# A change to a kernel

A Trainium2 kernel in Tile for eight cores. Each change is traced through the code before it is run; then its result is given, and at the end why.

## The inputs

From the reference program:

~~~python
kernel_name = 'mk_xattn_ffn_d1_seqx_r4_635667'
~~~

The reference program's inputs, by name, type and shape, before any split over the cores:

~~~text
x: bfloat16 [2, 1024, 256]
ctx_1024: bfloat16 [2, 64, 256]
L0_xattn_Wq: bfloat16 [256, 256]
L0_xattn_bq: bfloat16 [256]
L0_xattn_Wk: bfloat16 [256, 256]
L0_xattn_bk: bfloat16 [256]
L0_xattn_Wv: bfloat16 [256, 256]
L0_xattn_bv: bfloat16 [256]
L0_ffn_Wq: bfloat16 [256, 512]
L0_ffn_Wkv: bfloat16 [256, 1024]
L0_ffn_Ws: bfloat16 [256, 8]
L0_ffn_Wo: bfloat16 [8, 64, 256]
L0_ffn_bo: bfloat16 [8, 256]
~~~

## The kernel

This version passes the check below.

~~~python
import numpy as np
import concourse.bass as bass
from concourse import mybir
from concourse.libnrt import PhysicalAddress
from concourse.masks import make_identity
from concourse.replica_groups import (
    get_dma_mask_from_physical,
    logical_to_physical_core_id,
)
AF = mybir.ActivationFunctionType
ALU = mybir.AluOpType
AX = mybir.AxisListType
BF = mybir.dt.bfloat16
F32 = mybir.dt.float32
POOL = mybir.EngineType.Pool
SP = mybir.EngineType.SP
ENGINES = [mybir.EngineType.PE, mybir.EngineType.Activation, mybir.EngineType.DVE, POOL, SP]
EPS = 1e-5
LOW, HIGH = 1e-25, 1e30
SUMS = 8 * 256
CHIP = [list(range(8))]
PAIRS = 4
VC = 260
def input_shard_spec():
    return {
        "x": ("core_a", ("core_b", "hbm"), None),
        "ctx_1024": ("core_a", None, None),
    }
def _place(arm):
    rank = arm.logical % 8
    base = arm.logical - rank
    return rank, [logical_to_physical_core_id(base + q, arm.node_id_4) for q in range(8)]
class _InOrder:
    def __init__(self, tc, engine):
        self._tc, self._engine = tc, engine
    def __getattr__(self, name):
        call = getattr(self._engine, name)
        return lambda *a, **k: self._tc.keep_in_program_order(call(*a, **k))
def kernel(tc, ins, outs):
    nc = tc.nc
    pe, act, dve, pool = (_InOrder(tc, e) for e in (nc.tensor, nc.scalar, nc.vector, nc.gpsimd))
    out = outs[0]
    with (
        tc.sbuf_pool(name="const", bufs=1) as cp,
        tc.sbuf_pool(name="pt", bufs=4) as ptp,
        tc.psum_pool(name="ps", bufs=1) as pp,
    ):
        def sb(shape, name, dt=BF):
            return cp.tile(shape, dt, name=name)
        ctx = sb([64, 256], "ctx")
        x_sb = sb([128, 2, 256], "x_sb")
        wq = sb([128, 2, 256], "wq")
        wk = sb([128, 2, 256], "wk")
        wv = sb([128, 2, 256], "wv")
        bq = sb([128, 2], "bq")
        bv = sb([1, 256], "bv")
        wqf = sb([128, 2, 512], "wqf")
        wkvf = sb([128, 2, 1024], "wkvf")
        ws = sb([128, 2, 8], "ws")
        wo = sb([128, 4, 256], "wo")
        bo = sb([128, 256], "bo")
        pool.memset(bo[:], 0.0)
        for dst, src in (
            (wk, ins["L0_xattn_Wk"][:, :].rearrange("(k p) c -> p k c", p=128)),
            (ctx, ins["ctx_1024"][0]),
            (x_sb, ins["x"][0].rearrange("(p j) c -> p j c", j=2)),
            (wq, ins["L0_xattn_Wq"][:, :].rearrange("(k p) c -> p k c", p=128)),
            (wv, ins["L0_xattn_Wv"][:, :].rearrange("(k p) c -> p k c", p=128)),
            (bq, ins["L0_xattn_bq"][:].rearrange("(k p) -> p k", p=128)),
            (bv, ins["L0_xattn_bv"][:].unsqueeze(0)),
            (wkvf, ins["L0_ffn_Wkv"][:, :].rearrange("(k p) d -> p k d", p=128)),
            (wqf, ins["L0_ffn_Wq"][:, :].rearrange("(k p) d -> p k d", p=128)),
            (ws, ins["L0_ffn_Ws"][:, :].rearrange("(k p) h -> p k h", p=128)),
            (wo, ins["L0_ffn_Wo"][:, :, :].flatten().rearrange("(g p e) -> p g e", p=128, e=256)),
            (bo[0:8], ins["L0_ffn_bo"][:, :]),
        ):
            nc.sync.dma_start(out=dst if isinstance(dst, bass.AP) else dst[:], in_=src)
        eps = sb([128, 1], "eps", F32)
        dve.memset(eps[:], EPS)
        warm = sb([128, 1], "warm")
        act.preload_act_table_set("natural_log_exp_and_others")
        act.activation(warm[:], eps[:], AF.Ln)
        ones = sb([128, 128], "ones")
        dve.memset(ones[:], 1.0)
        ident = sb([128, 128], "ident")
        make_identity(nc, ident[:])
        qT = [sb([128, PAIRS, 128], f"qT{j}") for j in range(2)]
        ko = [sb([128, PAIRS, 128], f"ko{j}") for j in range(2)]
        vo = [sb([128, 2 * VC], f"vo{j}") for j in range(2)]
        kr = [sb([128, 3, PAIRS * 128], f"kr{j}") for j in range(2)]
        vr = [sb([128, 3, 2 * VC], f"vr{j}") for j in range(2)]
        for j in range(2):
            pool.memset(vo[j][:].rearrange("p (b e) -> p b e", e=65)[:, :, 64:65], 1.0)
        every = [sb([128, 8, 256], f"every{j}") for j in range(2)]
        again = [sb([128, 8, 256], f"again{j}") for j in range(2)]
        n_own = sb([1, 16], "n_own", F32)
        n_all = sb([1, 8, 16], "n_all", F32)
        pool.memset(n_own[:], 0.0)
        identf = sb([128, 128], "identf", F32)
        pool.tensor_copy(identf[:], ident[:])
        def ps_s(shape, name, dt=F32):
            return pp.tile(shape, dt, name=name, tag="s", bufs=2)
        def ps_a(i, shape, name, dt=F32):
            return pp.tile(shape, dt, name=name, tag=f"a{i}")
        def ptr(out_ap, in_ap, n=128):
            pe.transpose(out_ap, in_ap, ident[:n, :n])
        def keep_warm(dump, n):
            for _ in range(n):
                pe.matmul(dump, ones[:], ones[:], start=True, stop=True, skip_group_check=True)
        kc_ps = ps_a(3, [128, 512], "kc_ps")
        keep_warm(kc_ps[:, 384:512], 18)
        wkT = sb([128, 2, 256], "wkT")
        wkT_ps = [ps_a(c, [128, 256], f"wkT_ps{c}", BF) for c in range(2)]
        for c in range(2):
            for k in range(2):
                ptr(wkT_ps[c][:, k * 128:(k + 1) * 128], wk[:, k, c * 128:(c + 1) * 128])
        ctxT_ps = ps_a(2, [128, 2, 64], "ctxT_ps", BF)
        for c in range(2):
            ptr(ctxT_ps[:, c], ctx[:, c * 128:(c + 1) * 128], 64)
        act.copy(wkT[:, 0], wkT_ps[0][:])
        dve.tensor_copy(wkT[:, 1], wkT_ps[1][:])
        ctxT = sb([128, 2, 64], "ctxT")
        dve.tensor_copy(ctxT[:], ctxT_ps[:])
        xT_ps = ps_s([128, 2, 256], "xT_ps", BF)
        xT = sb([128, 2, 256], "xT")
        def turn_x(j):
            cols = slice(j * 128, (j + 1) * 128)
            for c in range(2):
                ptr(xT_ps[:, c, cols], x_sb[:, j, c * 128:(c + 1) * 128])
        keep_warm(kc_ps[:, 384:512], 2)
        turn_x(0)
        wqs = sb([128, 2], "wqs", F32)
        wqsb = sb([128, 2, 2], "wqsb")
        junk = sb([128, 256], "junk")
        for k in range(2):
            act.activation(junk[:], wq[:, k], AF.Copy, accum_out=wqs[:, k:k + 1])
        pool.tensor_copy(wqsb[:, 0], wqs[:])
        pool.tensor_tensor(wqsb[:, 1], wqs[:], wqsb[:, 0], op=ALU.subtract)
        st = [sb([128, 6], f"st{i}", F32) for i in range(4)]
        mv = sb([128, 4, 2], "mv", F32)
        rst = [sb([128, n], f"rs{i}", F32) for i, n in enumerate((2, 1, 1))]
        rs = [rst[0][:, 0:1], rst[0][:, 1:2], rst[1][:], rst[2][:]]
        def inverse_std(t, i, n):
            act.activation(t, mv[:, i:i + n, 1], AF.Ln, bias=eps[:])
            act.activation(t, t, AF.Exp, scale=-0.5)
        for j in range(2):
            dve.bn_stats(st[j][:], x_sb[:, j])
        kcv = kc_ps[:, 0:128].rearrange("p (m s) -> p m s", m=2)
        for m in range(2):
            for k in range(2):
                pe.matmul(kcv[:, m], wkT[:, k, m * 128:(m + 1) * 128], ctxT[:, k], start=(k == 0), stop=(k == 1))
        kc = sb([128, 2, 2, 64], "kc")
        dve.tensor_copy(kc[:, 0], kcv)
        for j in range(2):
            dve.bn_aggr(mv[:, j], st[j][:])
        dve.tensor_tensor(kc[:, 1], kcv, kc[:, 0], op=ALU.subtract)
        turn_x(1)
        act.copy(xT[:], xT_ps[:])
        inverse_std(rst[0][:], 0, 2)
        wvT_ps = ps_s([128, 2, 256], "wvT_ps", BF)
        for k in range(2):
            for c in range(2):
                ptr(wvT_ps[:, c, k * 128:(k + 1) * 128], wv[:, k, c * 128:(c + 1) * 128])
        wvT = sb([128, 2, 256], "wvT")
        m_ps = ps_a(0, [128, 2, 64], "m_ps")
        for half in range(2):
            for m in range(2):
                for k in range(2):
                    pe.matmul(m_ps[:, m], wq[:, k, m * 128:(m + 1) * 128], kc[:, half, k], start=(half + m + k == 0), stop=(half + k == 2), skip_group_check=True)
        bqk_ps = ps_a(1, [128, 2, 64], "bqk_ps")
        for half in range(2):
            for k in range(2):
                pe.matmul(bqk_ps[:, 0], bq[:, k:k + 1].to_broadcast([128, 128]), kc[:, half, k], start=(half + k == 0), stop=(half + k == 2), skip_group_check=True)
        for a, b in ((0, 0), (1, 0), (0, 1)):
            for k in range(2):
                pe.matmul(bqk_ps[:, 1], wqsb[:, a, k:k + 1].to_broadcast([128, 128]), kc[:, b, k], start=False, stop=(b + k == 2), skip_group_check=True)
        m_sb = sb([128, 2, 2, 64], "m_sb")
        dve.tensor_copy(m_sb[:, 0], m_ps[:])
        dve.tensor_tensor(m_sb[:, 1], m_ps[:], m_sb[:, 0], op=ALU.subtract)
        bqk = sb([128, 64], "bqk", F32)
        act.copy(bqk[:], bqk_ps[:, 0])
        act.copy(wvT[:], wvT_ps[:])
        nm = sb([128, 2], "nm", F32)
        t0 = sb([128, 2, 64], "t0", F32)
        dve.scalar_tensor_tensor(nm[:], mv[:, 0:2, 0], -1.0, rst[0][:], op0=ALU.mult, op1=ALU.mult)
        for j in range(2):
            dve.scalar_tensor_tensor(t0[:, j], bqk_ps[:, 1], nm[:, j:j + 1], bqk[:], op0=ALU.mult, op1=ALU.add)
        vc_ps = ps_a(2, [128, 512], "vc_ps")
        vc = sb([64, 2, 256], "vc")
        t1 = sb([128, 2, 64], "t1", F32)
        nmax = sb([128, 2], "nmax", F32)
        pc = sb([128, 2, 64], "pc")
        pcs = sb([128, 2], "pcs", F32)
        pcr = sb([128, 2], "pcr", F32)
        pcT = sb([64, 2, 128], "pcT")
        x1 = sb([128, 2, 256], "x1", F32)
        x1b = sb([128, 2, 2, 256], "x1b")
        h2 = sb([128, 2, 256], "h2")
        h2T = [sb([128, 2, 128], f"h2T{j}") for j in range(2)]
        mu2 = [mv[:, 2 + j, 0:1] for j in range(2)]
        sc_ps = [ps_a(3 - 3 * j, [128, 64], f"sc_ps{j}") for j in range(2)]
        for j in range(2):
            for half in range(2):
                for k in range(2):
                    pe.matmul(sc_ps[j][:], xT[:, k, j * 128:(j + 1) * 128], m_sb[:, half, k], start=(half + k == 0), stop=(half + k == 2))
        for k in range(2):
            pe.matmul(vc_ps[:64, 0:256], ctxT[:, k], wvT[:, k], start=(k == 0), stop=False)
        pe.matmul(vc_ps[:64, 0:256], ones[0:1, 0:64], bv[:], start=False, stop=True)
        for j in range(2):
            dve.scalar_tensor_tensor(t1[:, j], sc_ps[j][:], rs[j], t0[:, j], op0=ALU.mult, op1=ALU.add)
            dve.tensor_reduce(nmax[:, j:j + 1], t1[:, j], axis=AX.X, op=ALU.max, negate=True)
            act.activation(pc[:, j], t1[:, j], AF.Exp, bias=nmax[:, j:j + 1], accum_out=pcs[:, j:j + 1])
            if j == 0:
                act.copy(vc[:, 0], vc_ps[:64, 0:256])
        dump = ps_a(1, [128, 512], "dump")
        wsm_ps = dump[:, 128:136]
        for k in range(2):
            pe.matmul(wsm_ps, ones[:], ws[:, k], start=(k == 0), stop=(k == 1))
        wsf = sb([128, 2, 8], "wsf", F32)
        keep_warm(dump[:, 384:512], 8)
        pcT_ps = [dump[0:64, 0:64].bitcast(BF), ps_s([64, 128], "pcT_ps1", BF)[:]]
        for j in range(2):
            ptr(pcT_ps[j], pc[:, j])
        dve.tensor_copy(pcT[:, 0], pcT_ps[0])
        dve.tensor_tensor(vc[:, 1], vc_ps[:64, 0:256], vc[:, 0], op=ALU.subtract)
        act.copy(pcT[:, 1], pcT_ps[1])
        for j in range(2):
            dve.reciprocal(pcr[:, j:j + 1], pcs[:, j:j + 1])
        dve.scalar_tensor_tensor(wsf[:], wsm_ps.unsqueeze(1).to_broadcast([128, 2, 8]), -1.0 / 256, ws[:], op0=ALU.mult, op1=ALU.add)
        av_ps = [ps_a(2 + j, [128, 256], f"av_ps{j}") for j in range(2)]
        for j in range(2):
            for half in range(2):
                pe.matmul(av_ps[j][:], pcT[:, j], vc[:, half], start=(half == 0), stop=(half == 1))
        keep_warm(dump[:, 384:512], 6)
        x1T = sb([128, 2, 2, 128], "x1T", F32)
        x1T_ps = [ps_a(0, [128, 2, 128], "x1T_ps0"), ps_s([128, 2, 128], "x1T_ps1")]
        def residual(j):
            dve.scalar_tensor_tensor(x1[:, j], av_ps[j][:], pcr[:, j:j + 1], x_sb[:, j], op0=ALU.mult, op1=ALU.add)
        def moments(j):
            dve.bn_stats(st[2 + j][:], x1[:, j])
            dve.bn_aggr(mv[:, 2 + j], st[2 + j][:])
        def turn_x1(j):
            for c in range(2):
                pe.transpose(x1T_ps[j][:, c], x1[:, j, c * 128:(c + 1) * 128], identf[:])
        z = sb([128, 2, 8], "z", F32)
        ez = sb([128, 2, 8], "ez", F32)
        def logits(j, bank):
            z_ps = ps_a(bank, [128, 8], f"z_ps{j}")
            for k in range(2):
                pe.matmul(z_ps[:], x1T[:, j, k], wsf[:, k], start=(k == 0), stop=(k == 1))
            return z_ps
        def scale(j, z_ps):
            dve.tensor_scalar(z[:, j], z_ps[:], rs[2 + j], None, op0=ALU.mult)
        def turn_h2(j):
            h2T_ps = ps_s([128, 2, 128], f"h2T_ps{j}", BF) if j else ps_a(1, [128, 2, 128], f"h2T_ps{j}", BF)
            for c in range(2):
                ptr(h2T_ps[:, c], h2[:, j, c * 128:(c + 1) * 128])
            dve.tensor_copy(h2T[j][:], h2T_ps[:])
        def project(bank, w, out, j, half, copy):
            ps = bank if isinstance(bank, bass.AP) else ps_a(bank, [128, 2, 128], f"p_ps{bank}")[:]
            for i in range(2):
                for k in range(2):
                    p = 2 * half + i
                    pe.matmul(ps[:, i], w[:, k, p * 128:(p + 1) * 128], h2T[j][:, k], start=(i + k == 0), stop=(k == 1), skip_group_check=True)
            copy(out[j][:, 2 * half:2 * half + 2], ps)
        def project_v(j, g):
            ps = ps_a(1 + g, [128, 256], f"v_ps{j}{g}")
            for k in range(2):
                pe.matmul(ps[:], h2T[j][:, k], wkvf[:, k, 512 + 256 * g:768 + 256 * g], start=(k == 0), stop=(k == 1))
            dve.tensor_copy(vo[j][:, g * VC:(g + 1) * VC].rearrange("p (b e) -> p b e", e=65)[:, :, 0:64], ps[:].rearrange("p (b e) -> p b e", e=64))
        def normalize(j):
            dve.tensor_scalar(h2[:, j], x1[:, j], mu2[j], rs[2 + j], op0=ALU.subtract, op1=ALU.mult)
        residual(0)
        moments(0)
        turn_x1(0)
        keep_warm(dump[:, 384:512], 5)
        inverse_std(rst[1][:], 2, 1)
        act.copy(x1T[:, 0], x1T_ps[0][:])
        residual(1)
        turn_x1(1)
        act.copy(x1T[:, 1], x1T_ps[1][:])
        keep_warm(dump[:, 384:512], 4)
        dve.bn_stats(st[3][:], x1[:, 1])
        normalize(0)
        dve.bn_aggr(mv[:, 3], st[3][:])
        turn_h2(0)
        inverse_std(rst[2][:], 3, 1)
        z_ps = logits(0, 2)
        normalize(1)
        scale(0, z_ps)
        k_ps = ps_s([128, 2, 128], "k_ps")
        project(1, wkvf, ko, 0, 0, act.copy)
        project(k_ps[:], wkvf, ko, 0, 1, act.copy)
        turn_h2(1)
        project(0, wqf, qT, 0, 0, dve.tensor_copy)
        project(3, wqf, qT, 0, 1, act.copy)
        project(1, wkvf, ko, 1, 0, act.copy)
        project(2, wkvf, ko, 1, 1, dve.tensor_copy)
        units = []
        def own(t, j, pairs):
            units.extend((p, ko[t][:, p], vo[t][:], j) for p in pairs)
        def remote(t, j, pairs, peers=range(3)):
            units.extend((p, kr[t][:, x, p * 128:(p + 1) * 128], vr[t][:, x], j) for p in pairs for x in peers)
        own(0, 0, range(PAIRS))
        own(1, 0, range(PAIRS))
        for pairs in ((0, 1), (2, 3)):
            own(0, 1, pairs)
            own(1, 1, pairs)
        remote(0, 0, range(PAIRS))
        remote(0, 1, range(2))
        remote(0, 1, (2,), range(2))
        remote(1, 0, (3, 0, 1, 2))
        remote(0, 1, (2,), (2,))
        remote(1, 1, range(3))
        remote(0, 1, (3,))
        remote(1, 1, (3,))
        last = {(u[0], u[3]): i for i, u in enumerate(units)}
        groups = [range(i, i + 4) for i in range(0, len(units), 4)]
        s_of, e_of = {}, {}
        def scores(i):
            s = s_of[i] = ps_s([128, 2, 4, 128], "s")
            for n, u in enumerate(groups[i]):
                p, k, v, j = units[u]
                for h in range(2):
                    r = slice(h * 64, (h + 1) * 64)
                    pe.matmul(s[:, h, n], k[r], qT[j][r, p], start=True, stop=True)
        def exps(i):
            e = e_of[i] = ptp.tile([128, 2, 4, 128], BF, name="e")
            act.activation(e[:], s_of.pop(i)[:], AF.Exp, scale=0.125)
        acc = [None] * 3
        opened = set()
        def acc_of(p, j):
            return acc[j][:, p] if p < 3 else acc[2][:, j]
        def values(i):
            e = e_of.pop(i)
            for n, u in enumerate(groups[i]):
                p, k, v, j = units[u]
                va = v[:, p * 130:(p + 1) * 130].rearrange("p (h e) -> p h e", h=2)
                bank = j if p < 3 else 2
                for h in range(2):
                    pe.matmul(acc_of(p, j)[:, h], e[:, h, n], va[:, h], start=bank not in opened, stop=(u == last[p, j]), skip_group_check=True)
                    opened.add(bank)
        hs = sb([128, 2, 8], "hs", F32)
        hsb = sb([128, 2, 8], "hsb")
        hsT = sb([128, 2, 128], "hsT")
        pool.memset(hsT[:], 0.0)
        def head_scores():
            sg = sb([128, 2, 8], "sg", F32)
            dve.tensor_scalar(ez[:], ez[:], 1.0, None, op0=ALU.add)
            dve.reciprocal(sg[:], ez[:])
            top = sb([128, 2, 8], "top", F32)
            rest = sb([128, 2, 8], "rest", F32)
            for j in range(2):
                dve.max(top[:, j], sg[:, j])
            dve.memset(top[:, :, 3:8], 2.0)
            for j in range(2):
                dve.match_replace(out=rest[:, j], in_to_replace=top[:, j], in_values=sg[:, j], imm_value=-1.0)
            dve.scalar_tensor_tensor(hs[:], rest[:], 0.0, sg[:], op0=ALU.is_lt, op1=ALU.mult)
            dve.tensor_copy(hsb[:], hs[:])
        def turn_scores():
            hsT_ps = ps_a(1, [8, 2, 128], "hsT_ps", BF)
            for j in range(2):
                ptr(hsT_ps[:, j], hsb[:, j])
            dve.tensor_copy(hsT[0:8], hsT_ps[:])
        cnt = sb([128, 2, 2], "cnt", F32)
        onesf = sb([128, 1], "onesf", F32)
        pool.memset(onesf[:], 1.0)
        def count(n_ps, cols, first=True, final=True):
            for i, col in enumerate(cols):
                pe.matmul(n_ps, col, onesf[:], start=(first and i == 0), stop=(final and i == len(cols) - 1), skip_group_check=True)
        q_s = sb([128, 128], "q_s")
        k_s = sb([128, 8, 128], "k_s")
        v_s = sb([128, 8, 130], "v_s")
        h_s = sb([128, 2], "h_s", F32)
        w_s = sb([128, 256], "w_s")
        s_sb = sb([128, 1024], "slow_s", F32)
        e_sb = sb([128, 1024], "slow_e")
        eT = sb([128, 8, 128], "slow_eT")
        st_s = sb([128, 3], "slow_st", F32)
        o_s = sb([128, 2, 64], "slow_o")
        oT_s = sb([128, 128], "slow_oT")
        y_s = sb([128, 256], "slow_y", F32)
        def slow(j):
            open_s = ps_a(3, [128, 256], f"open_s{j}")
            pe.matmul(open_s[:], hsT[:, j], bo[:], start=True, stop=True)
            dve.tensor_tensor(y_s[:], open_s[:], x1[:, j], op=ALU.add)
            with tc.For_i(0, PAIRS) as p:
                pool.tensor_copy(q_s[:].unsqueeze(1), qT[j][:, bass.ds(p, 1)])
                pool.tensor_copy(h_s[:], hs[:, j, bass.ds(p * 2, 2)])
                pool.tensor_copy(w_s[:].unsqueeze(1), wo[:, bass.ds(p, 1)])
                for t in range(2):
                    pool.tensor_copy(k_s[:, t:t + 1], ko[t][:, bass.ds(p, 1)])
                    pool.tensor_copy(v_s[:, t], vo[t][:, bass.ds(p * 130, 130)])
                    pool.tensor_copy(k_s[:, 2 + 3 * t:5 + 3 * t], kr[t][:, :, bass.ds(p * 128, 128)])
                    pool.tensor_copy(v_s[:, 2 + 3 * t:5 + 3 * t], vr[t][:, :, bass.ds(p * 130, 130)])
                for h in range(2):
                    r = slice(h * 64, (h + 1) * 64)
                    for c in range(2):
                        sl_ps = ps_a(1, [128, 512], f"sl_ps{j}{h}{c}")
                        pe.matmul(sl_ps[:], q_s[r], k_s[r, c * 4:(c + 1) * 4], start=True, stop=True)
                        dve.tensor_copy(s_sb[:, c * 512:(c + 1) * 512], sl_ps[:])
                    dve.tensor_reduce(st_s[:, 0:1], s_sb[:], axis=AX.X, op=ALU.max)
                    dve.tensor_scalar(st_s[:, 0:1], st_s[:, 0:1], -0.125, None, op0=ALU.mult)
                    act.activation(e_sb[:], s_sb[:], AF.Exp, bias=st_s[:, 0:1], scale=0.125, accum_out=st_s[:, 1:2])
                    eT_ps = ps_a(1, [128, 8, 128], f"eT_ps{j}{h}", BF)
                    for i in range(8):
                        ptr(eT_ps[:, i], e_sb[:, i * 128:(i + 1) * 128])
                    dve.tensor_copy(eT[:], eT_ps[:])
                    so_ps = ps_a(3, [128, 64], f"so_ps{j}{h}")
                    for i in range(8):
                        pe.matmul(so_ps[:], eT[:, i], v_s[:, i, h * 65:h * 65 + 64], start=(i == 0), stop=(i == 7))
                    dve.reciprocal(st_s[:, 2:3], st_s[:, 1:2])
                    dve.tensor_tensor(st_s[:, 2:3], st_s[:, 2:3], h_s[:, h:h + 1], op=ALU.mult)
                    dve.tensor_scalar(o_s[:, h], so_ps[:], st_s[:, 2:3], None, op0=ALU.mult)
                oT_ps = ps_a(1, [128, 128], f"oT_ps{j}", BF)
                ptr(oT_ps[:], o_s[:].rearrange("p h e -> p (h e)"))
                dve.tensor_copy(oT_s[:], oT_ps[:])
                sy_ps = ps_a(3, [128, 256], f"sy_ps{j}")
                pe.matmul(sy_ps[:], oT_s[:], w_s[:], start=True, stop=True)
                dve.tensor_tensor(y_s[:], sy_ps[:], y_s[:], op=ALU.add)
            dve.tensor_copy(y[j][:], y_s[:])
        o2 = [sb([128, PAIRS, 2, 64], f"o2{j}") for j in range(2)]
        o2T = [sb([128, PAIRS, 128], f"o2T{j}") for j in range(2)]
        y = [sb([128, 256], f"y{j}") for j in range(2)]
        def weigh(j, p, n=1):
            a = acc[j][:, p:p + n] if p < 3 else acc[2][:, j:j + 1]
            ok = sb([128, 2, n, 2], f"ok{j}{p}", F32)
            hw = hs[:, j, 2 * p:2 * (p + n)].rearrange("p (n h) -> p n h", h=2)
            w = sb([128, n, 2], f"w{j}{p}", F32)
            dve.reciprocal(w[:], a[:, :, :, 64])
            dve.tensor_scalar(ok[:, 0], a[:, :, :, 64], LOW, None, op0=ALU.is_gt)
            dve.tensor_tensor(w[:], w[:], hw, op=ALU.mult)
            dve.tensor_tensor(o2[j][:, p:p + n], a[:, :, :, 0:64], w[:].unsqueeze(3).to_broadcast([128, n, 2, 64]), op=ALU.mult)
            dve.scalar_tensor_tensor(ok[:, 1], a[:, :, :, 64], HIGH, ok[:, 0], op0=ALU.is_lt, op1=ALU.mult, accum_out=cnt[:, j, p // 3:p // 3 + 1])
        def turn(j, p, n=1, copy=dve.tensor_copy):
            o2T_ps = ps_a(2 if p == 3 else 1, [128, n, 128], f"o2T_ps{j}{p}", BF)
            for i in range(n):
                ptr(o2T_ps[:, i], o2[j][:, p + i].rearrange("p h e -> p (h e)"))
            copy(o2T[j][:, p:p + n], o2T_ps[:])
        y_ps = [None, None]
        def open_y(j):
            if j == 0:
                y_ps[0] = ps_a(3, [128, 256], "y_ps0")[:]
                pe.matmul(y_ps[0], hsT[:, 0], bo[:], start=True, stop=False, skip_group_check=True)
                return
            y_ps[1] = [ps_s([128, 128], "y_ps10"), ps_a(3, [128, 128], "y_ps11")]
            for c in range(2):
                cols = slice(c * 128, (c + 1) * 128)
                pe.matmul(y_ps[1][c][:], hsT[:, 1], bo[:, cols], start=True, stop=False, skip_group_check=True)
                for i in range(2):
                    pe.matmul(y_ps[1][c][:], ident[:], x1b[:, i, 1, cols], start=False, stop=False, skip_group_check=True)
        def project_y(j, p):
            if j == 0:
                pe.matmul(y_ps[0], o2T[0][:, p], wo[:, p], start=False, stop=(p == PAIRS - 1), skip_group_check=True)
                return
            for c in range(2):
                pe.matmul(y_ps[1][c][:], o2T[1][:, p], wo[:, p, c * 128:(c + 1) * 128], start=False, stop=(p == PAIRS - 1), skip_group_check=True)
        def add_up(j):
            if j == 0:
                dve.tensor_tensor(y[0][:], y_ps[0], x1[:, 0], op=ALU.add)
                return
            act.copy(y[1][:, 0:128], y_ps[1][0][:])
            dve.tensor_copy(y[1][:, 128:256], y_ps[1][1][:])
        def send(cc, j, dst, parts, sems):
            for arm in tc.SwitchCoreId([POOL], n=256):
                r, phys = _place(arm)
                for part, sem in zip(parts, sems):
                    if r:
                        cc.remote_dma_fused([
                            bass.RemoteDMATransfer(
                                dma_engine_mask=get_dma_mask_from_physical(phys[r], phys[0]),
                                srcs=[y[j][part]],
                                dsts=[bass.Dst(dst[part, r, :], rid=arm.pa.rid, pnc=PhysicalAddress.from_phys(phys[0]).pnc, write_sem=sem.sem)],
                            )
                        ])
        rows = out[:, :, :].flatten().rearrange("(r p j f) -> j p r f", r=8, p=128, j=2)
        def store(cc, j, src, parts, sems):
            for part, sem in zip(parts, sems):
                cc.wait_inc(sem, 3 * 16 + 4 * 8, acquire=[src[part]])
                nc.sync.dma_start(out=rows[j, part, 1:8], in_=src[part, 1:8])
        scores(0)
        exps(0)
        project(0, wqf, qT, 1, 0, dve.tensor_copy)
        scores(1)
        project_v(0, 0)
        scores(2)
        project(3, wqf, qT, 1, 1, dve.tensor_copy)
        project_v(0, 1)
        scores(3)
        project_v(1, 0)
        project_v(1, 1)
        pieces = []
        for j in range(2):
            pieces.append((kr[j][:], ko[j][:].rearrange("p g n -> p (g n)")))
            pieces.extend((vr[j][:, :, g * VC:(g + 1) * VC], vo[j][:, g * VC:(g + 1) * VC]) for g in range(2))
        with tc.collective(replica_groups=CHIP, shared_outs=[dst for dst, _ in pieces], sems=len(pieces)) as cc:
            for arm in tc.SwitchCoreId([POOL], n=256):
                r, phys = _place(arm)
                first = r - r % 4
                mask = 0xFFFF
                for q in range(first, first + 4):
                    mask &= get_dma_mask_from_physical(phys[r], phys[q])
                assert mask == 0xFFFF
                for (dst, src), sem in zip(pieces, cc.sems):
                    dsts = [
                        bass.Dst(
                            dst[:, (r - q) % 4 - 1],
                            rid=arm.pa.rid,
                            pnc=PhysicalAddress.from_phys(phys[q]).pnc,
                            write_sem=sem.sem,
                        )
                        for q in range(first, first + 4)
                        if q != r
                    ]
                    cc.remote_dma_fused([bass.RemoteDMATransfer(dma_engine_mask=mask, srcs=[src], dsts=dsts)])
            for (dst, _), sem in zip(pieces, cc.sems):
                cc.wait_inc(sem, 48, acquire=[dst])
        for j in range(2):
            pool.tensor_copy(x1b[:, 0, j], x1[:, j])
            pool.tensor_tensor(x1b[:, 1, j], x1[:, j], x1b[:, 0, j], op=ALU.subtract)
        n = len(groups)
        assert n == 16
        acc[0] = ps_a(3, [128, 3, 2, 65], "acc0")
        acc[1] = ps_a(2, [128, 3, 2, 65], "acc1")
        acc[2] = ps_a(0, [128, 2, 2, 65], "acc2")
        done = 0
        def values_to(i):
            nonlocal done
            while done < i:
                values(done)
                done += 1
        for i in range(1, 13):
            exps(i)
            if i == 8:
                act.activation(ez[:], z[:], AF.Exp, scale=-1.0)
            if i > 1:
                scores(i + 2)
            if i > 1:
                values_to(i if i < 10 else i + 1)
            if i == 5:
                scale(1, logits(1, 1))
            if i == 8:
                head_scores()
            if i == 9:
                turn_scores()
            if i == 10:
                weigh(0, 3)
            if i == 11:
                weigh(0, 0, 3)
        exps(13)
        scores(15)
        turn(0, 0, 4)
        values_to(14)
        exps(14)
        exps(15)
        values_to(15)
        weigh(1, 0, 3)
        open_y(0)
        for p in range(PAIRS):
            project_y(0, p)
        add_up(0)
        whole = [slice(0, 128)]
        halves = [slice(0, 64), slice(64, 128)]
        shared = [t[:] for t in every + again] + [n_all[:]]
        with tc.collective(replica_groups=CHIP, shared_outs=shared, sems=6, stream="rows") as cc:
            for arm in tc.SwitchCoreId([POOL, SP], n=256):
                if _place(arm)[0] == 0:
                    nc.sync.dma_start(out=rows[0, :, 0], in_=y[0][:])
                    cc.wait_entry_barrier(synchronizes=shared)
                    store(cc, 0, every[0], whole, cc.sems[0:1])
            send(cc, 0, every[0], whole, cc.sems[0:1])
            values_to(16)
            weigh(1, 3)
            turn(1, 0, 3, act.copy)
            open_y(1)
            turn(1, 3)
            for p in range(3):
                project_y(1, p)
            project_y(1, 3)
            n_ps = ps_a(1, [1, 1], "n_ps")
            count(n_ps[:], [cnt[:, j, i:i + 1] for j in range(2) for i in range(2)])
            add_up(1)
            send(cc, 1, every[1], halves, cc.sems[1:3])
            dve.tensor_copy(n_own[:, 0:1], n_ps[:])
            cc.remote_dma_broadcast_einops(n_all[:], n_own[:], remote_sem=cc.sems[3], repeat="R p f -> S p R f")
            for arm in tc.SwitchCoreId([POOL, SP], n=256):
                if _place(arm)[0] == 0:
                    nc.sync.dma_start(out=rows[1, :, 0], in_=y[1][:])
                    store(cc, 1, every[1], halves, cc.sems[1:3])
            cc.wait_inc(cc.sems[3], 16, acquire=[n_all[:]])
            n_sum = sb([1, 1], "n_sum", F32)
            n_int = sb([1, 1], "n_int", mybir.dt.int32)
            dve.tensor_reduce(n_sum[:], n_all[:, :, 0], axis=AX.X, op=ALU.add)
            dve.tensor_copy(n_int[:], n_sum[:])
            n_reg = nc.values_load(n_int[0:1, 0:1], engines=ENGINES, min_val=0, max_val=8 * SUMS)
            with tc.If(n_reg < 8 * SUMS, preferred_fallthrough_block=False):
                for j in range(2):
                    slow(j)
                    send(cc, j, again[j], whole, cc.sems[4 + j:5 + j])
                for arm in tc.SwitchCoreId([POOL, SP], n=256):
                    if _place(arm)[0] == 0:
                        for j in range(2):
                            nc.sync.dma_start(out=rows[j, :, 0], in_=y[j][:])
                            store(cc, j, again[j], whole, cc.sems[4 + j:5 + j])
~~~

## The check

Each version is built for the chip and then run in the instruction-level simulator with its race detector on. The run must end, and the outputs must be finite and agree with the reference within bounds. A version can fail by a data race, a semaphore race, a deadlock, NaN or inf, wrong values, a read of memory that it has not written, or a refusal by the build. The simulator fills memory that was never written with NaN and refuses most reads of bytes that still belong to an earlier tile. Tile gives a tile its slot at its first write; tiles of one tag take their slots in the order in which the code first writes them, while other ready work may be reordered; a deadlock over slots is found when the kernel is built. The race detector takes semaphore waits and drains, with what follows from them, as order. Queue order serves between TensorE's matmuls and transposes, except in the row-tile case below; on another engine it does not order a compute instruction's write after an earlier compute instruction's read, whatever the distance. It also counts as data races, when nothing orders them, two engines on one PSUM bank and 32-partition quadrant, reads included; two matmuls from different row tiles of one tiling mode into one bank and quadrant; and two Pool instructions in which different Q7 cores both read or both write the same 16 partitions, the cores being counted from each operand's start partition. A wait on an engine's compute instruction covers its earlier compute instructions. Most reads of SBUF or PSUM bytes last written under another tensor's name are refused, padding included.

## Change 1, to the kernel above

~~~diff
--- before.py
+++ after.py
@@ -53,12 +53,13 @@
         wk = sb([128, 2, 256], "wk")
         wv = sb([128, 2, 256], "wv")
         bq = sb([128, 2], "bq")
-        bv = sb([1, 256], "bv")
+        bv = sb([128, 256], "bv")
         wqf = sb([128, 2, 512], "wqf")
         wkvf = sb([128, 2, 1024], "wkvf")
         ws = sb([128, 2, 8], "ws")
         wo = sb([128, 4, 256], "wo")
         bo = sb([128, 256], "bo")
+        pool.memset(bv[:], 0.0)
         pool.memset(bo[:], 0.0)
         for dst, src in (
             (wk, ins["L0_xattn_Wk"][:, :].rearrange("(k p) c -> p k c", p=128)),
@@ -67,7 +68,7 @@
             (wq, ins["L0_xattn_Wq"][:, :].rearrange("(k p) c -> p k c", p=128)),
             (wv, ins["L0_xattn_Wv"][:, :].rearrange("(k p) c -> p k c", p=128)),
             (bq, ins["L0_xattn_bq"][:].rearrange("(k p) -> p k", p=128)),
-            (bv, ins["L0_xattn_bv"][:].unsqueeze(0)),
+            (bv[0:1], ins["L0_xattn_bv"][:].unsqueeze(0)),
             (wkvf, ins["L0_ffn_Wkv"][:, :].rearrange("(k p) d -> p k d", p=128)),
             (wqf, ins["L0_ffn_Wq"][:, :].rearrange("(k p) d -> p k d", p=128)),
             (ws, ins["L0_ffn_Ws"][:, :].rearrange("(k p) h -> p k h", p=128)),
@@ -133,7 +134,7 @@
         wqsb = sb([128, 2, 2], "wqsb")
         junk = sb([128, 256], "junk")
         for k in range(2):
-            act.activation(junk[:], wq[:, k], AF.Copy, accum_out=wqs[:, k:k + 1])
+            act.activation(junk[:], wq[:, k], AF.Copy, scale=-1.0, accum_out=wqs[:, k:k + 1])
         pool.tensor_copy(wqsb[:, 0], wqs[:])
         pool.tensor_tensor(wqsb[:, 1], wqs[:], wqsb[:, 0], op=ALU.subtract)
         st = [sb([128, 6], f"st{i}", F32) for i in range(4)]
@@ -155,7 +156,7 @@
             dve.bn_aggr(mv[:, j], st[j][:])
         dve.tensor_tensor(kc[:, 1], kcv, kc[:, 0], op=ALU.subtract)
         turn_x(1)
-        act.copy(xT[:], xT_ps[:])
+        dve.tensor_copy(xT[:], xT_ps[:])
         inverse_std(rst[0][:], 0, 2)
         wvT_ps = ps_s([128, 2, 256], "wvT_ps", BF)
         for k in range(2):
@@ -178,11 +179,11 @@
         dve.tensor_copy(m_sb[:, 0], m_ps[:])
         dve.tensor_tensor(m_sb[:, 1], m_ps[:], m_sb[:, 0], op=ALU.subtract)
         bqk = sb([128, 64], "bqk", F32)
+        act.copy(wvT[:], wvT_ps[:])
         act.copy(bqk[:], bqk_ps[:, 0])
-        act.copy(wvT[:], wvT_ps[:])
         nm = sb([128, 2], "nm", F32)
         t0 = sb([128, 2, 64], "t0", F32)
-        dve.scalar_tensor_tensor(nm[:], mv[:, 0:2, 0], -1.0, rst[0][:], op0=ALU.mult, op1=ALU.mult)
+        pool.tensor_tensor(nm[:], mv[:, 0:2, 0], rst[0][:], op=ALU.mult)
         for j in range(2):
             dve.scalar_tensor_tensor(t0[:, j], bqk_ps[:, 1], nm[:, j:j + 1], bqk[:], op0=ALU.mult, op1=ALU.add)
         vc_ps = ps_a(2, [128, 512], "vc_ps")
@@ -199,38 +200,36 @@
         h2T = [sb([128, 2, 128], f"h2T{j}") for j in range(2)]
         mu2 = [mv[:, 2 + j, 0:1] for j in range(2)]
         sc_ps = [ps_a(3 - 3 * j, [128, 64], f"sc_ps{j}") for j in range(2)]
+        pe.matmul(vc_ps[:64, 0:256], ones[:, 0:64], bv[:], start=True, stop=False)
+        for k in range(2):
+            pe.matmul(vc_ps[:64, 0:256], ctxT[:, k], wvT[:, k], start=False, stop=(k == 1))
         for j in range(2):
             for half in range(2):
                 for k in range(2):
                     pe.matmul(sc_ps[j][:], xT[:, k, j * 128:(j + 1) * 128], m_sb[:, half, k], start=(half + k == 0), stop=(half + k == 2))
-        for k in range(2):
-            pe.matmul(vc_ps[:64, 0:256], ctxT[:, k], wvT[:, k], start=(k == 0), stop=False)
-        pe.matmul(vc_ps[:64, 0:256], ones[0:1, 0:64], bv[:], start=False, stop=True)
+        act.copy(vc[:, 0], vc_ps[:64, 0:256])
         for j in range(2):
             dve.scalar_tensor_tensor(t1[:, j], sc_ps[j][:], rs[j], t0[:, j], op0=ALU.mult, op1=ALU.add)
             dve.tensor_reduce(nmax[:, j:j + 1], t1[:, j], axis=AX.X, op=ALU.max, negate=True)
             act.activation(pc[:, j], t1[:, j], AF.Exp, bias=nmax[:, j:j + 1], accum_out=pcs[:, j:j + 1])
-            if j == 0:
-                act.copy(vc[:, 0], vc_ps[:64, 0:256])
+        dve.tensor_tensor(vc[:, 1], vc_ps[:64, 0:256], vc[:, 0], op=ALU.subtract)
         dump = ps_a(1, [128, 512], "dump")
+        keep_warm(dump[:, 384:512], 10)
+        pcT_ps = [dump[0:64, 0:64].bitcast(BF), ps_s([64, 128], "pcT_ps1", BF)[:]]
+        for j in range(2):
+            ptr(pcT_ps[j], pc[:, j])
+        dve.tensor_copy(pcT[:, 0], pcT_ps[0])
+        act.copy(pcT[:, 1], pcT_ps[1])
+        for j in range(2):
+            dve.reciprocal(pcr[:, j:j + 1], pcs[:, j:j + 1])
+        av_ps = [ps_a(2 + j, [128, 256], f"av_ps{j}") for j in range(2)]
+        for j in range(2):
+            for half in range(2):
+                pe.matmul(av_ps[j][:], pcT[:, j], vc[:, half], start=(half == 0), stop=(half == 1))
         wsm_ps = dump[:, 128:136]
         for k in range(2):
-            pe.matmul(wsm_ps, ones[:], ws[:, k], start=(k == 0), stop=(k == 1))
+            pe.matmul(wsm_ps, ones[:], ws[:, k], start=(k == 0), stop=(k == 1), skip_group_check=True)
         wsf = sb([128, 2, 8], "wsf", F32)
-        keep_warm(dump[:, 384:512], 8)
-        pcT_ps = [dump[0:64, 0:64].bitcast(BF), ps_s([64, 128], "pcT_ps1", BF)[:]]
-        for j in range(2):
-            ptr(pcT_ps[j], pc[:, j])
-        dve.tensor_copy(pcT[:, 0], pcT_ps[0])
-        dve.tensor_tensor(vc[:, 1], vc_ps[:64, 0:256], vc[:, 0], op=ALU.subtract)
-        act.copy(pcT[:, 1], pcT_ps[1])
-        for j in range(2):
-            dve.reciprocal(pcr[:, j:j + 1], pcs[:, j:j + 1])
-        dve.scalar_tensor_tensor(wsf[:], wsm_ps.unsqueeze(1).to_broadcast([128, 2, 8]), -1.0 / 256, ws[:], op0=ALU.mult, op1=ALU.add)
-        av_ps = [ps_a(2 + j, [128, 256], f"av_ps{j}") for j in range(2)]
-        for j in range(2):
-            for half in range(2):
-                pe.matmul(av_ps[j][:], pcT[:, j], vc[:, half], start=(half == 0), stop=(half == 1))
         keep_warm(dump[:, 384:512], 6)
         x1T = sb([128, 2, 2, 128], "x1T", F32)
         x1T_ps = [ps_a(0, [128, 2, 128], "x1T_ps0"), ps_s([128, 2, 128], "x1T_ps1")]
@@ -271,6 +270,7 @@
         def normalize(j):
             dve.tensor_scalar(h2[:, j], x1[:, j], mu2[j], rs[2 + j], op0=ALU.subtract, op1=ALU.mult)
         residual(0)
+        dve.scalar_tensor_tensor(wsf[:], wsm_ps.unsqueeze(1).to_broadcast([128, 2, 8]), -1.0 / 256, ws[:], op0=ALU.mult, op1=ALU.add)
         moments(0)
         turn_x1(0)
         keep_warm(dump[:, 384:512], 5)
~~~

### Trace

1. The diff, hunk by hunk.
 - `bv` grows from `[1, 256]` to `[128, 256]`; `pool.memset(bv[:], 0.0)` is added, and the DMA target becomes `bv[0:1]`.
 - The `wqs` activations gain `scale=-1.0`.
 - The `xT` copy moves from ScalarE to VectorE (tag `s`).
 - The `wvT` copy goes ahead of the `bqk` copy on ScalarE.
 - `nm` moves from VectorE to a Pool multiply without the -1.0.
 - The `vc_ps` matmuls (tag `a2`) go before the `sc_ps` matmuls (`a3`, `a0`), with the bias first as K=128. The `vc[:, 0]` copy goes ahead of the exps, and the `vc[:, 1]` subtraction ahead of `dump`.
 - In `dump` (`a1`), ten warm matmuls and the `pcT` transposes now precede `wsm_ps`, which follows the `av_ps` matmuls and gains `skip_group_check=True`.
 - The `wsf` instruction moves after `residual(0)`.

2. `bv`. Are all 128 partitions written before `pe.matmul(vc_ps[:64, 0:256], ones[:, 0:64], bv[:], start=True, stop=False)`? The memset writes zero to 128 x 256 elements and the DMA then writes row 0. Both name tile `bv`, so the write-after-write and the matmul read are tracked dependencies. `bv[0:1]` is an AP, as `isinstance(dst, bass.AP)` needs, and its shape `[1, 256]` equals `unsqueeze(0)` of 256. Contraction: row 0 gives 1 x bv, rows 1 to 127 give 1 x 0, so each of the 64 output rows gets bv. `ones` is set by `dve.memset(ones[:], 1.0)`. The 512 bytes per partition were reserved already by the old shape. The Pool memsets start at partition 0, so each Q7 core stays on its own 16 partitions.

3. Sign. Does the negation cancel exactly once? With S the column sum, `wqs` is now -S. `wqsb[:, 0]` is its bf16 rounding and `wqsb[:, 1]` the remainder, both negated. `bqk_ps[:, 1]` becomes -(S.kc). `nm` becomes +mean x rstd. The product in `t0` is (-(S.kc)) x (mean x rstd), the old value. `wqs` is read only by the two `wqsb` lines, `wqsb` only by the three bqk passes, and `nm` only by `t0`. The Trainium skill, on ScalarE, gives func(scale * in + bias) with an accumulator that adds the results, so the scale reaches `accum_out`. `junk` has no reader. The sign closes.

4. Pool multiply `pool.tensor_tensor(nm[:], mv[:, 0:2, 0], rst[0][:], op=ALU.mult)`. Operands: `nm`, `mv` and `rst[0]` are all SBUF fp32, with shapes `[128,2]`, `[128,2]` (step 2) and `[128,2]`. No PSUM is touched, so GpSimd can access all three. Producers: two `bn_aggr` on VectorE and the ScalarE Exp of `inverse_std`. The consumer is `t0` on VectorE. These are cross-engine edges on named tiles, and Tile makes the semaphores. Its Pool predecessor is the `wqsb` subtraction, a different output from partition 0; no core reads another core's partitions. Could the Pool queue close a cycle? Pool waits for `wqs`, which waits for the `wq` DMA, then for `rst[0]`; ScalarE's Ln and Exp need only `mv` and `eps`. No cycle.

5. `dve.tensor_copy(xT[:], xT_ps[:])`. VectorE order is `kc[:, 0]`, two `bn_aggr`, `kc[:, 1]`, `xT`, then `m_sb`. PE order is kc matmuls, `turn_x(1)`, `wvT_ps` transposes, `m_ps`. The copy needs `turn_x(1)`, which precedes every matmul that needs `kc`. So VectorE waits only for PE work already able to run. Both column halves of `xT_ps` for both c are written: 4 transposes over 2 x 256. PSUM reads of bf16 are legal.

6. Tag `s` with two slots: `xT_ps` takes one, `wvT_ps` the other, `pcT_ps1` next, then `x1T_ps1`. First-write order is unchanged. `pcT_ps1` needs either slot freed, and the VectorE copy does that for the slot of `xT_ps` well before. `x1T_ps1` too needs either slot free, and that of `wvT_ps` is freed by `act.copy(wvT[:], wvT_ps[:])`, now even earlier.

7. `vc_ps`. Tag `a2` goes `ctxT_ps`, `vc_ps`, `av_ps0`. `ctxT_ps` is released by the early `ctxT` copy. The three matmuls run start=True, False, False, with stop only at k=1. No other start enters that bank, so the sum is bias + k=0 + k=1. All three now have 128 rows, so no row-tile mix is left here. PE waits for `wvT`, which ScalarE writes after `wvT_ps` only; `bqk` comes later on ScalarE and does not hold it. Next, `act.copy(vc[:, 0], ...)` waits for these matmuls, which precede `sc_ps` on PE. The exps behind it wait for `t1`, from `sc_ps`. No cycle. VectorE's subtraction is placed after both reductions; it needs `vc[:, 0]`, a ScalarE instruction ahead of the exps. Both reads of `vc_ps` precede `av_ps0`'s first write, so the slot is freed. Are the two reading engines ordered in the bank? The subtraction reads `vc[:, 0]`, so it follows the copy.

8. `dump`, tag `a1`: `bqk_ps` must be released first. Its readers are `act.copy(bqk...)` and the two `t0` lines, none of which wait for PE work behind `dump`. Then PE writes columns 384:512 ten times, and the transpose writes partitions 0:64 of fp32 columns 0:64 (128 bf16). VectorE copies that to `pcT[:, 0]`. The `av_ps` matmuls need `pcT` and both halves of `vc`, all issued earlier. Then wsm writes columns 128:136: k=0 starts and k=1 accumulates with nothing between.

9. Does anything destroy `wsm_ps` before the now later `wsf` read? Six warm matmuls follow with start=True in the same bank. The Trainium skill, on PSUM, says such a start clears bits over the bank but not data, and columns 384:512 are disjoint from 128:136. The wsm group is finished, so lost bits change nothing. The value stands.

10. Do PE and VectorE collide in `dump`? Reads are `pcT_ps[0]` (before wsm in program order) and `wsm_ps` (after the six, before the five). Both are views of one tile, and Tile serializes two engines in one bank of a tensor. So wsm waits for the `pcT[:, 0]` copy, `wsf` waits for the six, and the next five wait for `wsf`. VectorE's order is `residual(0)`, `wsf`, `moments(0)`. `residual(0)` needs `av_ps0`, ahead of the six on PE. PE's `turn_x1(0)` needs `residual(0)` only. No loop of waits.

11. `wsf` before its reader: `logits(0, 2)` comes after `normalize(0)` and `turn_h2(0)`, and the dependency on tile `wsf` is tracked. `turn_h2(0)` takes `a1` only after `dump`'s last accesses, including `wsf`, all earlier in program order. Tag `a3` goes `sc_ps0`, `av_ps1`, and `a0` goes `m_ps`, `sc_ps1`, `x1T_ps0`; the readers are before each successor.

12. Removed instructions include one VectorE `nm`, the old `vc[:, 0]` branch, the old `wsf` and warm lines. Each result still has one writer before its readers: `nm`, `vc[:, 0]`, `vc[:, 1]`, `wsf`, `pcT`, `pcr`. No semaphore is named in these regions, and the collectives are untouched.

13. Weighing. No fault was found. The riskiest new access is the late `wsf` read of `wsm_ps` in the shared bank, closed by the disjoint 384:512 columns and the same-tile bank serialization. A smaller unknown is `AF.Copy` with a scale, which the ACTIVATE formula covers. The forecast is a pass with reference-level values.

Verdict before the run: it passes the check (chance of passing: 91 in 100).

### Result

The version passed the check.

## Why change 1 passed

A near version deadlocked:

~~~text
concourse.bass_interp.DeadlockException: Deadlock detected!
Tile h2T_ps0_365 (needed by I-366, InstMatmult from kernel.py::38) is waiting for a slot of tag 'a1' of pool 'ps' (bufs=1); all of that tag's slots are held by dump_303.
If the tiles on a line above must be live at the same time, raise bufs= for their tag or give some of them another tag.
Core 0, ins I-367, InstMatmult from kernel.py::38 deadlocked waiting for instruction I-366, InstMatmult from kernel.py::38 to start in instruction I-367
Core 0, ins I-368, InstTensorCopy from kernel.py::38 deadlocked waiting for instruction I-366, InstMatmult from kernel.py::38 to complete in instruction I-368
[cut]
~~~

From that version to this one:

~~~diff
--- before.py
+++ after.py
@@ -271,4 +271,5 @@
             dve.tensor_scalar(h2[:, j], x1[:, j], mu2[j], rs[2 + j], op0=ALU.subtract, op1=ALU.mult)
         residual(0)
+        dve.scalar_tensor_tensor(wsf[:], wsm_ps.unsqueeze(1).to_broadcast([128, 2, 8]), -1.0 / 256, ws[:], op0=ALU.mult, op1=ALU.add)
         moments(0)
         turn_x1(0)
@@ -284,5 +285,4 @@
         dve.bn_aggr(mv[:, 3], st[3][:])
         turn_h2(0)
-        dve.scalar_tensor_tensor(wsf[:], wsm_ps.unsqueeze(1).to_broadcast([128, 2, 8]), -1.0 / 256, ws[:], op0=ALU.mult, op1=ALU.add)
         inverse_std(rst[2][:], 3, 1)
         z_ps = logits(0, 2)
~~~

The move of `wsf` is where this version could most easily have broken. Tag `a1` has one slot: `ps_a` leaves `bufs` to the pool, whose `bufs=1`. `wsm_ps` is `dump[:, 128:136]`, so `dump` keeps that slot until `wsf` has read it. The next tile of the tag is `h2T_ps0`, first written in `turn_h2(0)`. Here `wsf` follows `residual(0)`, ahead of `turn_h2(0)`, so the slot is released, once the nine warm matmuls written between them have run too, without any work behind `turn_h2(0)`.

In the near version `wsf` stood after `turn_h2(0)`. Its message says `h2T_ps0_365`, needed by I-366, waits for `a1`, held by `dump_303`, and that I-368, a tensor copy, waits for I-366. That copy is likely `dve.tensor_copy(h2T[j][:], h2T_ps[:])`. `wsf` was behind it on VectorE, which `keep_in_program_order` holds to the written order. So the transpose waited for `wsf`, and `wsf` for the copy of the transpose. The printed lines do not name `wsf`; that link comes from the code. The deciding rule, one live holder of the slot, comes from the message and the code.

The value survives the six warm matmuls: they write columns 384:512, and the Trainium skill's PSUM page says a start clears bits over the bank, not data.

On a chip. No chip run of this version is shown, and a pass in the simulator leaves that open.

The trace in hindsight. The forecast was right. Step 11 decided it: `turn_h2(0)` takes `a1` after `dump`'s last accesses, `wsf` included. Step 9 closes the value.

Four side claims are too narrow:
- Step 3, "`wqsb` only by the three bqk passes": the Pool subtraction that makes `wqsb[:, 1]` also reads `wqsb[:, 0]`.
- Step 4, "need only `mv` and `eps`": the Exp also reads the Ln result in `rst[0]`.
- Step 7, "after `wvT_ps` only": the in-order ScalarE queue also puts the `inverse_std` pair first.
- Step 10, "needs `residual(0)` only": `turn_x1(0)` also needs `identf` and the `a0` slot of `sc_ps1`.

None makes a cycle, and the sign of step 3 still closes. The pass settles for the simulator the doubt over `AF.Copy` with a scale.

To carry over. When a read of a view of a single-slot PSUM tile is moved later, check that it still precedes, on its in-order engine, every instruction that waits for the next tile of that tag. Count the views: the read of `wsm_ps` is a read of `dump`.
